# A change to a kernel

A Trainium2 kernel in raw Bass. Each change is traced through the code before it is run; then its result is given, and at the end why.

## The inputs

From the reference program:

~~~python
kernel_name = 'mk_macaron_d2_jaxref_r4_5e682b'
~~~

The reference program's inputs, by name, type and shape:

~~~text
L0_attn_x: float32 [2, 1024, 512]
L0_attn_Wq: float32 [512, 512]
L0_attn_bq: float32 [512]
L0_attn_Wk: float32 [128, 512]
L0_attn_bk: float32 [128]
L0_attn_Wv: float32 [128, 512]
L0_attn_bv: float32 [128]
L0_attn_Wo: float32 [512, 512]
L0_attn_bo: float32 [512]
L0_ffn_gate_w: float32 [512, 1536]
L0_ffn_up_w: float32 [512, 1536]
L0_ffn_down_w: float32 [1536, 512]
L0_ffn_gate_scale: float32 [1536]
L0_ffn_up_scale: float32 [1536]
L0_ffn_down_scale: float32 [512]
L1_attn_w_attn: float32 [512, 1536]
L1_attn_w_proj: float32 [512, 512]
L1_ffn_w_gate: float32 [2048, 512]
L1_ffn_w_up: float32 [2048, 512]
L1_ffn_w_down: float32 [512, 2048]
~~~

## The kernel

This version passes the check below.

~~~python
from contextlib import ExitStack
import numpy as np
import concourse.bass as bass
from concourse import mybir
F32 = mybir.dt.float32
F32R = mybir.dt.float32r
F16 = mybir.dt.float16
BF16 = mybir.dt.bfloat16
FP8 = mybir.dt.float8e4
ALU = mybir.AluOpType
ACT = mybir.ActivationFunctionType
AX = mybir.AxisListType
P = 128
BATCH, SEQ, D = 2, 1024, 512
TOK = BATCH * SEQ
NT = TOK // P
ST = SEQ // P
KT = D // P
CH = 512
NC = TOK // CH
CT = CH // P
HEADS, HD = 16, 32
HPG = P // HD
KV0 = 4
VW = 98
EPS = 1e-5
MASKED = -1e30
FP8_TRN_MAX = 240.0
FP8_FN_MAX = 448.0
NAN_SCALE = 3.4e38 / 464.0
P_SCALE_LN = float(np.log(1024.0))
class Lane:
    def __init__(self, name):
        self.name, self.ops, self.seen, self.last = name, [], {}, None
    def need(self, *tokens):
        for t in tokens:
            if isinstance(t, list):
                self.need(*t)
            elif t is not None and self.seen.get(t[0].name, 0) < t[1]:
                self.seen[t[0].name] = t[1]
                self.ops.append((None, t[0].handle, t[1]))
    def do(self, emit, *tokens, mark=None):
        self.need(*tokens)
        token = mark.up(1) if mark else None
        self.ops.append((emit, mark.handle if mark else None, 1))
        self.last = token
        return token
    def dma(self, out, in_, *tokens, mark):
        self.need(*tokens)
        token = mark.up(16)
        self.ops.append((lambda e, out=out, in_=in_: e.dma_start(out, in_), mark.handle, 16))
        return token
    def play(self, engine):
        for emit, sem, value in self.ops:
            if emit is None:
                engine.wait_ge(sem, value)
            else:
                ins = emit(engine)
                if sem is not None:
                    ins.then_inc(sem, value)
class Sem:
    def __init__(self, ctx, nc, name):
        self.name, self.handle, self.count = name, ctx.enter_context(nc.semaphore(name)), 0
    def up(self, by):
        self.count += by
        return self, self.count
class Ring:
    def __init__(self, views, free=()):
        self.views, self.free, self.at = views, [list(free) for _ in views], 0
    def take(self):
        i = self.at % len(self.views)
        self.at += 1
        return i, self.views[i], self.free[i]
class Banks:
    def __init__(self, view):
        self.view, self.n = view, view.shape[1]
        self.free, self.at = [[] for _ in range(self.n)], 0
    def take(self, width=1):
        if self.at + width > self.n:
            self.at = 0
        i = self.at
        self.at = (i + width) % self.n
        free = [t for f in self.free[i:i + width] for t in f]
        for k in range(i, i + width):
            self.free[k] = free
        return self.view[:, i:i + width, :], free
def build(nc, a, out):
    with ExitStack() as ctx:
        pe, act, dve, pool, sp = (Lane(n) for n in ("pe", "act", "dve", "pool", "sp"))
        sems = {}
        def S(name):
            if name not in sems:
                sems[name] = Sem(ctx, nc, name)
            return sems[name]
        def sbuf(scope, name, shape, dt=F32):
            return scope.enter_context(nc.sbuf_tensor(name, shape, dt))
        x = sbuf(ctx, "x", [P, NT, D])
        hA = [sbuf(ctx, f"hA_{p}", [P, KT, SEQ], F32R) for p in ("hi", "lo")]
        ident = sbuf(ctx, "ident", [P, P])
        ident_b = sbuf(ctx, "ident_b", [P, P], BF16)
        mask_q = sbuf(ctx, "mask_q", [P, P], BF16)
        mask_k = sbuf(ctx, "mask_k", [P, P], BF16)
        stats = sbuf(ctx, "stats", [P, CT, 6])
        meanvar = sbuf(ctx, "meanvar", [P, NT, 2])
        rstd = sbuf(ctx, "rstd", [P, NT])
        minus_half = sbuf(ctx, "minus_half", [P, CT])
        p_scale = sbuf(ctx, "p_scale", [P, 1])
        tmp = [sbuf(ctx, f"tmp{i}", [P, D]) for i in range(2)]
        psum = ctx.enter_context(nc.psum_tensor("psum", [P, 6, 512], F32))
        acc = ctx.enter_context(nc.psum_tensor("acc", [P, 2, 512], F32))
        slots = Banks(psum[:, :, :])
        banks = Ring([acc[:, 0, :], acc[:, 1, :]])
        tmps = Ring(tmp)
        c0 = pool.do(lambda e: e.memset(ident[:], 0.0), mark=S("const"))
        c1 = pool.do(lambda e: e.memset(ident_b[:], 0.0), mark=S("const"))
        c2 = pool.do(lambda e: e.memset(mask_q[:], 0.0), mark=S("const"))
        c3 = pool.do(lambda e: e.memset(mask_k[:], 0.0), mark=S("const"))
        pool.do(lambda e: e.memset(minus_half[:], -0.5), mark=S("const"))
        pool.do(lambda e: e.memset(p_scale[:], P_SCALE_LN), mark=S("const"))
        for t in (ident, ident_b):
            pool.do(lambda e, t=t: e.affine_select(
                out=t[:], in_=t[:], compare_op=ALU.not_equal, fill=1.0, base=0,
                pattern=[[-1, P]], channel_multiplier=1), c0, c1, c2, c3, mark=S("const"))
        pool.do(lambda e: e.affine_select(
            out=mask_q[:], in_=mask_q[:], compare_op=ALU.is_ge, fill=MASKED, base=0,
            pattern=[[-1, P]], channel_multiplier=1), mark=S("const"))
        consts = pool.do(lambda e: e.affine_select(
            out=mask_k[:], in_=mask_k[:], compare_op=ALU.is_ge, fill=MASKED, base=0,
            pattern=[[1, P]], channel_multiplier=-1), mark=S("const"))
        x_rows = a["x"].rearrange("(t p) d -> t p d", p=P)
        x_ready = [sp.dma(x[:, t, :], x_rows[t], mark=S(f"x_in{t // CT}")) for t in range(NT)]
        x_ready = [x_ready[t // CT * CT + CT - 1] for t in range(NT)]
        x_read = [None] * NT
        def mm(out_, lhsT, rhs, start, stop, skip=False):
            return lambda e: e.matmul(out_, lhsT, rhs, start=start, stop=stop,
                                      skip_group_check=skip)
        def passes(out_, terms, *tokens, mark=None):
            pe.need(*tokens)
            for n, (w, m) in enumerate(terms):
                last = n == len(terms) - 1
                t = pe.do(mm(out_, w, m, n == 0, last), mark=mark if last else None)
            return t
        HI, LO = 0, 1
        THREE = ((HI, HI), (HI, LO), (LO, HI))
        def norm_stats(c):
            for i in range(CT):
                t = c * CT + i
                st = dve.do(lambda e, i=i, t=t: e.bn_stats(stats[:, i, :], x[:, t, :]),
                            x_ready[t], S_last.get("stats"), mark=S("ln_stats"))
            for i in range(CT):
                t = c * CT + i
                ag = dve.do(lambda e, i=i, t=t: e.bn_aggr(meanvar[:, t, :], stats[:, i, :]),
                            st, mark=S("ln_stats"))
            S_last["stats"] = ag
            tiles = slice(c * CT, (c + 1) * CT)
            ve = pool.do(lambda e: e.tensor_scalar(rstd[:, tiles], meanvar[:, tiles, 1], EPS, None,
                                                   ALU.add), ag, S_last.get("rstd"), mark=S("ln_rstd"))
            rs = pool.do(lambda e: e.tensor_tensor(rstd[:, tiles], rstd[:, tiles], minus_half[:],
                                                   ALU.pow), ve, consts, mark=S("ln_rstd"))
            return rs
        S_last = {}
        def norm_tile(t, rs, h, at, h_free):
            _, buf, free = tmps.take()
            hn = dve.do(lambda e: e.tensor_scalar(buf[:], x[:, t, :], meanvar[:, t, 0:1],
                                                  rstd[:, t:t + 1], ALU.subtract, ALU.mult),
                        rs, free, mark=S("ln_out"))
            S_last["rstd"] = hn
            ps, ps_free = slots.take()
            pe.need(hn, ps_free, consts)
            for k in range(KT):
                tp = pe.do(lambda e, k=k: e.transpose(ps[:, 0, k * P:(k + 1) * P],
                                                      buf[:, k * P:(k + 1) * P], ident[:]),
                           mark=S("ln_tp") if k == KT - 1 else None)
            free[:] = [tp]
            src = ps[:, 0, :].rearrange("p (k q) -> p k q", k=KT)
            return split_psum(src, [q[:, :, at:at + P] for q in h], tp, h_free, ps_free, "ln")
        def split_psum(src, dst, ready, dst_free, src_free, tag, scale=None):
            hi = act.do(lambda e: e.activation(dst[HI], src, ACT.Copy,
                                               scale=1.0 if scale is None else scale),
                        ready, dst_free, mark=S(f"{tag}_hi"))
            hi32 = dst[HI].bitcast(F32)
            if scale is None:
                lo = dve.do(lambda e: e.tensor_tensor(dst[LO], src, hi32, ALU.subtract),
                            hi, dst_free, mark=S(f"{tag}_lo"))
            else:
                lo = dve.do(lambda e: e.scalar_tensor_tensor(dst[LO], src, scale, hi32, ALU.mult,
                                                             ALU.subtract),
                            hi, dst_free, mark=S(f"{tag}_lo"))
            src_free[:] = [lo]
            return [hi, lo]
        def ends():
            return [l.last for l in (pe, act, dve, pool) if l.last is not None]
        hA_free = [[] for _ in range(2)]
        def ffn(tag, gate_d, up_d, down_d, hidden, gw, scales, quantised):
            with ExitStack() as sc:
                begin = ends()
                groups, MT = hidden // gw, gw // P
                parts = 1 if quantised else 2
                hB = [sbuf(sc, f"{tag}hB{p}", [P, KT, SEQ], F32R) for p in range(2)]
                h = [[q[:, :, c % 2 * CH:(c % 2 + 1) * CH] for q in (hA, hB)[c // 2]]
                     for c in range(NC)]
                h_free = [hA_free[0], hA_free[1], list(begin), list(begin)]
                wn = KT * gw
                w = [[[sbuf(sc, f"{tag}w{n}{b}{p}", [P, wn], F32R) for p in range(parts)]
                      for n in range(3)] for b in range(2)]
                w_free = [list(begin), list(begin)]
                raw = Ring([sbuf(sc, f"{tag}raw{i}", [P, wn]) for i in range(2)], begin)
                act_ = [[sbuf(sc, f"{tag}a{b}{p}", [P, MT, CH], F32R) for p in range(2)]
                        for b in range(2)]
                a_free = [list(begin), list(begin)]
                silu = Ring([sbuf(sc, f"{tag}silu{i}", [P, CH]) for i in range(2)], begin)
                prod = Ring([sbuf(sc, f"{tag}prod{i}", [P, CH]) for i in range(2)], begin)
                if quantised:
                    q8 = [sbuf(sc, f"{tag}q8{i}", [P, wn], FP8) for i in range(2)]
                    qb = [sbuf(sc, f"{tag}qb{i}", [P, wn], BF16) for i in range(3)]
                    qz = sbuf(sc, f"{tag}qz", [P, wn])
                    q_free = list(begin)
                    gs = sbuf(sc, f"{tag}gs", [P, hidden // P])
                    us = sbuf(sc, f"{tag}us", [P, hidden // P])
                    ds = sbuf(sc, f"{tag}ds", [P, D])
                    dso = [sbuf(sc, f"{tag}dso{i}", [P, D]) for i in range(2)]
                    dso = Ring(dso, begin)
                    sp.dma(gs[:], scales[0], begin, mark=S("scales"))
                    sp.dma(us[:], scales[1], mark=S("scales"))
                    sc_in = sp.dma(ds[:], scales[2], mark=S("scales"))
                def load_weights(g):
                    b = g % 2
                    tokens = []
                    for n, src in enumerate((gate_d, up_d, down_d)):
                        i, rb, r_free = raw.take()
                        landed = sp.dma(rb[:], src[g], r_free, mark=S(f"raw{i}"))
                        dst = [q[:] for q in w[b][n]]
                        if quantised:
                            tokens += round_fp8(rb[:], dst[0], landed, w_free[b], r_free)
                        else:
                            hi = pool.do(lambda e, d=dst, r=rb: e.tensor_copy(d[HI], r[:]),
                                         landed, w_free[b], mark=S("w_hi"))
                            lo = pool.do(lambda e, d=dst, r=rb: e.tensor_tensor(
                                d[LO], r[:], d[HI].bitcast(F32), ALU.subtract), hi, mark=S("w_lo"))
                            r_free[:] = [lo]
                            tokens += [hi, lo]
                    return tokens
                def round_fp8(src, dst, landed, dst_free, r_free):
                    one = act.do(lambda e: e.activation(q8[0][:], src, ACT.Copy, saturate=False),
                                 landed, q_free, mark=S("q8"))
                    half = act.do(lambda e: e.activation(q8[1][:], src, ACT.Copy, scale=0.5,
                                                         saturate=False), mark=S("q8"))
                    r_free[:] = [half]
                    m = FP8_TRN_MAX
                    low = dve.do(lambda e: e.tensor_scalar(qb[0][:], q8[0][:], m, -m, ALU.min,
                                                           ALU.max), one, q_free, mark=S("q_dve"))
                    clp = dve.do(lambda e: e.tensor_scalar(qb[1][:], q8[1][:], m / 2, -m / 2,
                                                           ALU.min, ALU.max), half, mark=S("q_dve"))
                    over = pool.do(lambda e: e.tensor_tensor(qb[2][:], q8[1][:], qb[1][:],
                                                             ALU.subtract), clp, q_free,
                                   mark=S("q_pool"))
                    q = dve.do(lambda e: e.scalar_tensor_tensor(qb[0][:], qb[2][:], 2.0, qb[0][:],
                                                                ALU.mult, ALU.add), low, over,
                               mark=S("q_dve"))
                    z = dve.do(lambda e: e.tensor_scalar(qz[:], qb[0][:], NAN_SCALE, 0.0, ALU.mult,
                                                         ALU.mult), q, q_free, mark=S("q_dve"))
                    res = pool.do(lambda e: e.tensor_tensor(dst, qb[0][:], qz[:], ALU.add), z,
                                  dst_free, mark=S("q_pool"))
                    q_free[:] = [res]
                    return [res]
                def gate_up(g, c, n, w_in, h_in):
                    b, wb = n % 2, w[g % 2]
                    views = [[q[:].rearrange("p (k m) -> p k m", k=KT) for q in wb[i]]
                             for i in range(2)]
                    pairs = ((HI, HI), (HI, LO)) if quantised else THREE
                    done, late = [], None
                    for m in range(MT):
                        mt = g * MT + m
                        ps, ps_free = slots.take(2)
                        toks = []
                        for i in range(2):
                            terms = [(views[i][wp][:, k, m * P:(m + 1) * P], h[c][hp][:, k, :])
                                     for k in range(KT) for wp, hp in pairs]
                            toks.append(passes(ps[:, i, :], terms, ps_free, w_in[g % 2], h_in,
                                               mark=S("gate_up")))
                        _, s, s_free = silu.take()
                        _, pr, p_free = prod.take()
                        if quantised:
                            sl = act.do(lambda e, s=s, ps=ps, mt=mt: e.activation(
                                s[:], ps[:, 0, :], ACT.Silu, scale=gs[:, mt:mt + 1]),
                                toks[0], s_free, sc_in, mark=S("silu"))
                            pt = dve.do(lambda e, s=s, ps=ps, pr=pr, mt=mt: e.scalar_tensor_tensor(
                                pr[:], ps[:, 1, :], us[:, mt:mt + 1], s[:], ALU.mult, ALU.mult),
                                toks[1], sl, p_free, sc_in, mark=S("prod"))
                        else:
                            sl = act.do(lambda e, s=s, ps=ps: e.activation(
                                s[:], ps[:, 0, :], ACT.Silu), toks[0], s_free, mark=S("silu"))
                            pt = dve.do(lambda e, s=s, ps=ps, pr=pr: e.tensor_tensor(
                                pr[:], ps[:, 1, :], s[:], ALU.mult), toks[1], sl, p_free,
                                mark=S("prod"))
                        s_free[:] = [pt]
                        ps_free[:] = [sl, pt]
                        hi = act.do(lambda e, pr=pr, m=m: e.activation(
                            act_[b][HI][:, m, :], pr[:], ACT.Copy), pt, a_free[b], mark=S("a_hi"))
                        if late:
                            done.append(late())
                        def late(pr=pr, m=m, hi=hi, p_free=p_free):
                            lo = dve.do(lambda e: e.tensor_tensor(
                                act_[b][LO][:, m, :], pr[:], act_[b][HI][:, m, :].bitcast(F32),
                                ALU.subtract), hi, a_free[b], mark=S("a_lo"))
                            p_free[:] = [lo]
                            return lo
                    done.append(late())
                    h_free[c][:] = [toks[1]]
                    return [done[-1], hi]
                def down(g, c, n, a_in, w_in):
                    b = n % 2
                    wd = [q[:].rearrange("p (m d) -> p m d", m=MT) for q in w[g % 2][2]]
                    pairs = ((HI, HI), (LO, HI)) if quantised else THREE
                    for i in range(CT):
                        t = c * CT + i
                        _, bank, free = banks.take()
                        terms = [(act_[b][ap][:, m, i * P:(i + 1) * P], wd[wp][:, m, :])
                                 for m in range(MT) for ap, wp in pairs]
                        y = passes(bank, terms, free, a_in, w_in[g % 2], mark=S("down"))
                        if quantised:
                            _, o, o_free = dso.take()
                            ev = dve.do(lambda e, o=o, bank=bank: e.scalar_tensor_tensor(
                                o[:], bank, 0.5, ds[:], ALU.mult, ALU.mult), y, o_free, sc_in,
                                mark=S("x_add"))
                            x_ready[t] = pool.do(lambda e, t=t, o=o: e.tensor_tensor(
                                x[:, t, :], x[:, t, :], o[:], ALU.add), ev, x_ready[t], S_last.get("rstd"),
                                mark=S("x_pool"))
                            o_free[:] = [x_ready[t]]
                            free[:] = [ev]
                        else:
                            x_ready[t] = dve.do(lambda e, t=t, bank=bank: e.scalar_tensor_tensor(
                                x[:, t, :], bank, 0.5, x[:, t, :], ALU.mult, ALU.add), y,
                                x_ready[t], mark=S("x_add"))
                            free[:] = [x_ready[t]]
                    a_free[b][:] = [y]
                    w_free[g % 2][:] = [y]
                w_in = [None, None]
                w_in[0] = load_weights(0)
                h_in = [None] * NC
                def norm(c):
                    rs = norm_stats(c)
                    h_in[c] = []
                    for i in range(CT):
                        h_in[c] += norm_tile(c * CT + i, rs, h[c], i * P, h_free[c])
                norm(0)
                pending = None
                n = 0
                for g in range(groups):
                    for c in range(NC):
                        if c == 1 and g + 1 < groups:
                            w_in[(g + 1) % 2] = load_weights(g + 1)
                        a_in = gate_up(g, c, n, w_in, h_in[c])
                        if g == 0 and c + 1 < NC:
                            norm(c + 1)
                        if pending:
                            down(*pending, w_in)
                        pending = (g, c, n, a_in)
                        n += 1
                down(*pending, w_in)
        def attention(tag, wd, kv_heads, scale, bias=None):
            grouped = kv_heads < HEADS
            with ExitStack() as sc:
                begin = ends()
                wbuf = sbuf(sc, f"{tag}w", [P, 2, 4, D], F32R)
                w_free = [list(begin), list(begin)]
                raw = Ring([sbuf(sc, f"{tag}raw{i}", [P, D]) for i in range(2)], begin)
                v = sbuf(sc, f"{tag}v", [P, ST, kv_heads, VW], BF16)
                k_st = sbuf(sc, f"{tag}kst", [P, HPG, SEQ], F32R)
                q_st = sbuf(sc, f"{tag}qst", [P, HPG, SEQ], F32R)
                k_free = [list(begin) for _ in range(HPG)]
                q_free = [list(begin) for _ in range(HPG)]
                stage = {n: [sbuf(sc, f"{tag}{n}s{p}", [P, SEQ], F32R) for p in range(2)]
                         for n in "qk"}
                stage_free = {n: list(begin) for n in "qk"}
                y = sbuf(sc, f"{tag}y", [P, ST, D])
                den = sbuf(sc, f"{tag}den", [P, ST, HEADS])
                y_free = list(begin)
                negmax = sbuf(sc, f"{tag}negmax", [P, ST])
                mcol = Ring([sbuf(sc, f"{tag}mcol{i}", [P, 2 * ST]) for i in range(2)], begin)
                mrow = Ring([sbuf(sc, f"{tag}mrow{i}", [2 * ST, P]) for i in range(2)], begin)
                const_in = []
                if bias:
                    rope_d, bq_d, bk_d, bv_d, bo_d = bias
                    rope = {n: sbuf(sc, f"{tag}rope{n}", [P, SEQ]) for n in "qk"}
                    bcol = sbuf(sc, f"{tag}bcol", [P, 4 + 1 + 1])
                    bo = sbuf(sc, f"{tag}bo", [P, D])
                    sp.dma(rope["q"][:], rope_d[0], begin, mark=S("bias"))
                    sp.dma(rope["k"][:], rope_d[1], mark=S("bias"))
                    sp.dma(bcol[:, 0:4], bq_d, mark=S("bias"))
                    sp.dma(bcol[:, 4:5], bk_d, mark=S("bias"))
                    sp.dma(bcol[:, 5:6], bv_d, mark=S("bias"))
                    const_in = [sp.dma(bo[:], bo_d, mark=S("bias"))]
                ones = pool.do(lambda e: e.memset(v[:, :, :, 0:1], 1.0), begin, mark=S("ones"))
                for j in range(HPG):
                    kones = dve.do(lambda e, j=j: e.memset(k_st[3 * HD:3 * HD + 2, j, :].bitcast(F32),
                                                            1.0), begin, mark=S("k_ones"))
                def load_pieces(names, slot, at=0):
                    toks = []
                    for n, (name, dst) in enumerate(names):
                        i, rb, r_free = raw.take()
                        landed = sp.dma(rb[:], name, r_free, mark=S(f"raw{i}"))
                        hi = pool.do(lambda e, d=dst, r=rb: e.tensor_copy(d[HI], r[:]), landed,
                                     w_free[slot], mark=S("w_hi"))
                        lo = pool.do(lambda e, d=dst, r=rb: e.tensor_tensor(
                            d[LO], r[:], d[HI].bitcast(F32), ALU.subtract), hi, w_free[1 - slot],
                            mark=S("w_lo"))
                        r_free[:] = [lo]
                        toks += [hi, lo]
                    return toks
                def wide(pieces):
                    return load_pieces([(pieces[k], (wbuf[:, 0, k, :], wbuf[:, 1, k, :]))
                                        for k in range(KT)], 0)
                def narrow(q_piece, k_piece, slot):
                    pcs = [(q_piece, (wbuf[:, slot, 0, :], wbuf[:, slot, 1, :]))]
                    if k_piece is not None:
                        pcs.append((k_piece, (wbuf[:, slot, 2, :], wbuf[:, slot, 3, :])))
                    hi_lo = []
                    for name, dst in pcs:
                        i, rb, r_free = raw.take()
                        landed = sp.dma(rb[:], name, r_free, mark=S(f"raw{i}"))
                        hi = pool.do(lambda e, d=dst, r=rb: e.tensor_copy(d[HI], r[:]), landed,
                                     w_free[slot], mark=S("w_hi"))
                        lo = pool.do(lambda e, d=dst, r=rb: e.tensor_tensor(
                            d[LO], r[:], d[HI].bitcast(F32), ALU.subtract), hi, mark=S("w_lo"))
                        r_free[:] = [lo]
                        hi_lo += [hi, lo]
                    return hi_lo
                def project(slot, at, c, *needs):
                    ps, ps_free = slots.take()
                    wv = [wbuf[:, slot, at + p, :].rearrange("p (k m) -> p k m", k=KT)
                          for p in range(2)]
                    terms = [(wv[wp][:, k, :], hA[hp][:, k, c * CH:(c + 1) * CH])
                             for k in range(KT) for wp, hp in THREE]
                    t = passes(ps[:, 0, :], terms, ps_free, *needs, mark=S("proj"))
                    return ps, ps_free, t
                def stage_piece(n, g, slot, at, c, *needs):
                    ps, ps_free, t = project(slot, at, c, *needs)
                    dst = [q[:, c * CH:(c + 1) * CH] for q in stage[n]]
                    return t, lambda: stage_split(n, g, c, ps, ps_free, dst, t)
                def stage_split(n, g, c, ps, ps_free, dst, t):
                    if not bias:
                        toks = split_psum(ps[:, 0, :], dst, t, stage_free[n], ps_free, "qk",
                                          scale=scale if n == "q" else None)
                    else:
                        _, buf, free = tmps.take()
                        col = bcol[:, g:g + 1] if n == "q" else bcol[:, 4:5]
                        rp = rope[n][:, c * CH:(c + 1) * CH]
                        r = dve.do(lambda e: e.scalar_tensor_tensor(
                            buf[:], ps[:, 0, :], col, rp, ALU.add, ALU.mult), t, free, const_in,
                            mark=S("rope"))
                        ps_free[:] = [r]
                        hi = act.do(lambda e: e.activation(dst[HI], buf[:], ACT.Copy), r,
                                    stage_free[n], mark=S("qk_hi"))
                        lo = dve.do(lambda e: e.tensor_tensor(dst[LO], buf[:], dst[HI].bitcast(F32),
                                                              ALU.subtract), hi, stage_free[n],
                                    mark=S("qk_lo"))
                        free[:] = [lo]
                        toks = [hi, lo]
                    return toks
                def stack(n, j, ready):
                    st, free = (q_st, q_free) if n == "q" else (k_st, k_free)
                    order = (HI, LO, HI) if n == "q" else (HI, HI, LO)
                    for r, part in enumerate(order):
                        t = sp.dma(st[r * HD:(r + 1) * HD, j, :].bitcast(F32),
                                   stage[n][part][j * HD:(j + 1) * HD, :].bitcast(F32),
                                   ready, free[j], mark=S(f"{n}_st{j}"))
                    return t
                def v_split(t, src, heads, ready, src_free):
                    n = heads * HD
                    part = [v[:, t, :, 1 + i * HD:1 + (i + 1) * HD] for i in range(3)]
                    s = src.rearrange("p (h d) -> p h d", d=HD)
                    v1 = act.do(lambda e: e.activation(part[0], s, ACT.Copy), ready, v_free,
                                mark=S("v1"))
                    _, buf, free = tmps.take()
                    r = buf[:, 0:n].rearrange("p (h d) -> p h d", d=HD)
                    r1 = dve.do(lambda e: e.tensor_tensor(r, s, part[0], ALU.subtract), v1, free,
                                mark=S("v_rest"))
                    src_free[:] = [r1]
                    v2 = act.do(lambda e: e.activation(part[1], r, ACT.Copy), r1, v_free,
                                mark=S("v2"))
                    v3 = dve.do(lambda e: e.tensor_tensor(part[2], r, part[1], ALU.subtract), v2,
                                v_free, mark=S("v3"))
                    free[:] = [v3]
                    return [v1, v2, v3]
                v_free = []
                for b in range(BATCH):
                    wv_in = wide(wd["v"]) if not grouped else narrow(wd["v"][0], wd["k"][0], 0)
                    h_in = []
                    for c in range(2):
                        rs = norm_stats(b * 2 + c)
                        for i in range(CT):
                            h_in += norm_tile(b * ST + c * CT + i, rs, hA, (c * CT + i) * P,
                                              hA_free[c])
                    if bias:
                        for t in range(b * ST, (b + 1) * ST):
                            x_ready[t] = pool.do(lambda e, t=t: e.tensor_tensor(
                                x[:, t, :], x[:, t, :], bo[:], ALU.add), S_last["rstd"],
                                x_ready[t], const_in, mark=S("x_pool"))
                    v_in = []
                    if grouped:
                        for c in range(2):
                            ps, ps_free, t = project(0, 0, c, wv_in, h_in)
                            _, buf, free = tmps.take()
                            vb = act.do(lambda e, ps=ps, buf=buf: e.activation(
                                buf[:], ps[:, 0, :], ACT.Identity, bias=bcol[:, 5:6]), t, free,
                                const_in, mark=S("v_bias"))
                            ps_free[:] = [vb]
                            ps2, ps2_free = slots.take()
                            pe.need(vb, ps2_free)
                            for i in range(CT):
                                tp = pe.do(lambda e, i=i, ps2=ps2, buf=buf: e.transpose(
                                    ps2[:, 0, i * P:(i + 1) * P], buf[:, i * P:(i + 1) * P],
                                    ident[:]), mark=S("v_tp"))
                            free[:] = [tp]
                            for i in range(CT):
                                v_in += v_split(c * CT + i, ps2[:, 0, i * P:(i + 1) * P], kv_heads,
                                                tp, ps2_free)
                        kt, k_toks = [], []
                        for c in range(2):
                            t, split = stage_piece("k", 0, 0, 2, c, wv_in, h_in)
                            k_toks += split()
                        w_free[0][:] = [t]
                        k_in = [stack("k", j, k_toks) for j in range(HPG)]
                        stage_free["k"][:] = list(k_in)
                    else:
                        for t in range(ST):
                            ps, ps_free = slots.take()
                            terms = [(hA[hp][:, k, t * P:(t + 1) * P], wbuf[:, wp, k, :])
                                     for k in range(KT) for wp, hp in THREE]
                            tok = passes(ps[:, 0, :], terms, ps_free, wv_in, h_in, mark=S("v_mm"))
                            v_in += v_split(t, ps[:, 0, :], kv_heads, tok, ps_free)
                        w_free[0][:] = [tok]
                        w_free[1][:] = [tok]
                        k_in = [None] * HPG
                    q_in = [None] * HPG
                    q_toks, k_toks2, w_g = [], [], {}
                    def group_weights(g):
                        w_g[g] = narrow(wd["q"][g], None if grouped else wd["k"][g], g % 2)
                    def group_piece(g, i):
                        n, c = ("q", "k")[i // 2], i % 2
                        if n == "k" and grouped:
                            return
                        if i == 0:
                            q_toks.clear()
                            k_toks2.clear()
                        t, split = stage_piece(n, g, g % 2, 0 if n == "q" else 2, c, w_g[g], h_in)
                        toks = q_toks if n == "q" else k_toks2
                        late.append(lambda: toks.extend(split()))
                        w_free[g % 2][:] = [t]
                        hA_free[c][:] = [t]
                    def stack_head(j):
                        q_in[j] = stack("q", j, list(q_toks))
                        stage_free["q"][:] = stage_free["q"][-3:] + [q_in[j]]
                        if not grouped:
                            k_in[j] = stack("k", j, list(k_toks2))
                            stage_free["k"][:] = stage_free["k"][-3:] + [k_in[j]]
                    def halves(ps, width):
                        return ps[:, 0:1, 0:width] if width <= CH else ps[:, :, 0:width // 2]
                    def head_of(n):
                        g, j = n // HPG, n % HPG
                        return (HPG * j + g, j, j) if grouped else (n, j, n)
                    def row_max(n, i):
                        _, j, _ = head_of(n)
                        w_ = (i + 1) * P
                        cols = max(w_, 2 * P)
                        pieces = 1 if cols <= CH else 2
                        ps, ps_free = slots.take(pieces)
                        pe.need(ps_free, q_in[j], k_in[j], consts)
                        pw = cols // pieces
                        for z in range(pieces):
                            pe.do(mm(ps[:, z, 0:pw], q_st[0:3 * HD, j, i * P:(i + 1) * P],
                                     k_st[0:3 * HD, j, z * pw:(z + 1) * pw], True, True))
                        end = w_ - (pieces - 1) * pw
                        t = pe.do(mm(ps[:, pieces - 1, end - P:end], ident_b[:], mask_q[:], False,
                                     True, True), mark=S("s_q"))
                        mx = dve.do(lambda e: e.tensor_reduce(
                            negmax[:, i:i + 1], halves(ps, w_), AX.XY, ALU.max, negate=True), t,
                            S_last.get("negmax"), mark=S("row_max"))
                        ps_free[:] = [mx]
                        return mx
                    def max_rows(n, mx):
                        _, j, _ = head_of(n)
                        _, mc, mc_free = mcol.take()
                        hi = dve.do(lambda e: e.tensor_copy(mc[:, 0:ST].bitcast(F32R), negmax[:]),
                                    mx, mc_free, mark=S("m_split"))
                        lo = dve.do(lambda e: e.tensor_tensor(mc[:, ST:2 * ST], negmax[:],
                                                              mc[:, 0:ST], ALU.subtract), hi,
                                    mark=S("m_split"))
                        S_last["negmax"] = lo
                        return n, j, mc, mc_free, lo
                    def turn_max(n, j, mc, mc_free, lo):
                        ps, ps_free = slots.take()
                        tp = pe.do(lambda e: e.transpose(ps[0:2 * ST, 0, 0:P], mc[:], ident[:]),
                                   lo, ps_free, mark=S("m_tp"))
                        mc_free[:] = [tp]
                        i, mr, mr_free = mrow.take()
                        cp = act.do(lambda e: e.activation(mr[:], ps[0:2 * ST, 0, 0:P], ACT.Copy),
                                    tp, mr_free, mark=S("m_row"))
                        ps_free[:] = [cp]
                        for r in range(2):
                            row = q_st[3 * HD + r:3 * HD + r + 1, j, :].bitcast(F32)
                            t = sp.dma(row.rearrange("o (i q) -> o i q", q=P),
                                       mr[r * ST:(r + 1) * ST, :], cp, q_free[j],
                                       mark=S(f"m_in{n % 2}"))
                        mr_free[:] = [t]
                        m_in[n] = t
                    def exp_keys(n, jt, m_in):
                        head, j, kv = head_of(n)
                        w_ = SEQ - jt * P
                        cols = max(w_, 2 * P)
                        pieces = 1 if cols <= CH else 2
                        pw, q0 = cols // pieces, SEQ - cols
                        skip = cols - w_
                        ps, ps_free = slots.take(pieces)
                        pe.need(ps_free, m_in, kones)
                        for z in range(pieces):
                            pe.do(mm(ps[:, z, 0:pw], k_st[0:3 * HD + 2, j, jt * P:(jt + 1) * P],
                                     q_st[0:3 * HD + 2, j, q0 + z * pw:q0 + (z + 1) * pw],
                                     True, True))
                        t = pe.do(mm(ps[:, 0, skip:skip + P], ident_b[:], mask_k[:], False, True,
                                     True), mark=S("s_k"))
                        if jt == ST - 1:
                            q_free[j][:] = [t]
                            if not grouped or n // HPG == HPG - 1:
                                k_free[j][:] = [t]
                        _, e_, e_free = e32.take()
                        src = halves(ps, w_) if pieces == 2 else ps[:, 0:1, skip:skip + w_]
                        dst = e_[:, 0:w_].rearrange("p (z w) -> p z w", z=pieces)
                        ex = act.do(lambda e: e.activation(dst, src, ACT.Exp, bias=p_scale[:]),
                                    t, e_free, consts, mark=S("exp"))
                        ps_free[:] = [ex]
                        _, (eh, el), e16_free = e16.take()
                        hi = None
                        if jt in HI_ON_ACT:
                            hi = act.do(lambda e: e.activation(
                                eh[:, 0:w_].rearrange("p (z w) -> p z w", z=pieces), src, ACT.Exp,
                                bias=p_scale[:]), e16_free, mark=S("p_hi_act"))
                            ps_free[:] = [hi]
                        return n, jt, w_, e_, e_free, ex, eh, el, e16_free, hi
                    def split_exp(n, jt, w_, e_, e_free, ex, eh, el, e16_free, hi):
                        if hi is None:
                            hi = dve.do(lambda e: e.tensor_copy(eh[:, 0:w_], e_[:, 0:w_]), ex,
                                        e16_free, mark=S("p_hi_dve"))
                        lane, nm = (pool, "p_lo_pool") if jt in LO_ON_POOL else (dve, "p_lo_dve")
                        lo = lane.do(lambda e: e.tensor_tensor(el[:, 0:w_], e_[:, 0:w_],
                                                               eh[:, 0:w_], ALU.subtract), hi,
                                     e16_free, mark=S(nm))
                        e_free[:] = [lo]
                        return n, jt, eh, el, [hi, lo], e16_free
                    acc_free = banks.free
                    def times_v(n, jt, eh, el, ready, e16_free):
                        head, _, kv = head_of(n)
                        pe.need(ready, v_in, ones)
                        if jt == 0:
                            pe.need(acc_free[0], acc_free[1])
                        for i in range(jt, ST):
                            o = acc[:, i // CT, i % CT * VW:i % CT * VW + 1 + 3 * HD]
                            q = slice((i - jt) * P, (i - jt + 1) * P)
                            first = jt == 0 and i % CT == 0
                            pe.do(mm(o, eh[:, q], v[:, jt, kv, 0:1 + 3 * HD], first, False, True))
                            t = pe.do(mm(o[:, 0:1 + 2 * HD], el[:, q], v[:, jt, kv, 0:1 + 2 * HD],
                                         False, i == jt, True),
                                      mark=S("pv") if i in (CT - 1, ST - 1) or i == jt else None)
                            if i == jt and i in (CT - 1, ST - 1):
                                take_y(n, i // CT, t)
                        e16_free[:] = [t]
                    def take_y(n, bank, t):
                        head, _, _ = head_of(n)
                        o = acc[:, bank, 0:CT * VW].rearrange("p (i w) -> p i w", w=VW)
                        parts = o[:, :, 1:1 + 3 * HD].rearrange("p i (s d) -> p i d s", s=3)
                        i0 = bank * CT
                        dve.do(lambda e: e.tensor_reduce(
                            y[:, i0:i0 + CT, head * HD:(head + 1) * HD], parts, AX.X, ALU.add), t,
                            y_free, mark=S("y_take"))
                        r = dve.do(lambda e: e.tensor_copy(den[:, i0:i0 + CT, head:head + 1],
                                                           o[:, :, 0:1]), t, y_free,
                                   mark=S("y_take"))
                        acc_free[bank][:] = [r]
                        taken[0] = r
                    taken = [None]
                    heads_sc = sc.enter_context(ExitStack())
                    now = ends()
                    e32 = Ring([sbuf(heads_sc, f"{tag}e{b}{i}", [P, SEQ]) for i in range(3)], now)
                    e16 = Ring([[sbuf(heads_sc, f"{tag}e{b}{p}{i}", [P, SEQ], F16)
                                 for p in range(2)] for i in range(4)], now)
                    group_weights(0)
                    group_weights(1)
                    late = []
                    for i in range(4):
                        group_piece(0, i)
                    for step in late:
                        step()
                    late.clear()
                    for j in range(HPG):
                        stack_head(j)
                    m_in = {}
                    def row_unit(u):
                        n, i = divmod(u, ST)
                        if n < HEADS:
                            mx = row_max(n, (u - AHEAD) % ST)
                            if i == ST - 1:
                                late.append(lambda m=max_rows(n, mx): turn_max(*m))
                    for u in range(AHEAD):
                        row_unit(u)
                    late.pop()()
                    fresh, behind = [], []
                    for n in range(HEADS):
                        g, j = divmod(n, HPG)
                        for s in range(ST):
                            put_off, late[:] = late[:], []
                            row_unit(n * ST + s + AHEAD)
                            fresh.append(exp_keys(n, s, m_in[n]))
                            if len(fresh) > 1:
                                behind.append(split_exp(*fresh.pop(0)))
                            if len(behind) > 2:
                                times_v(*behind.pop(0))
                            for step in put_off:
                                step()
                            if j == 0 and g + 1 < HPG and s % 2 == 1:
                                group_piece(g + 1, s // 2)
                        while late and j == 0:
                            late.pop(0)()
                        if g + 1 < HPG:
                            stack_head(j)
                        if j == 1 and g + 2 < HPG:
                            group_weights(g + 2)
                    wo_in = wide(wd["o"])
                    behind.append(split_exp(*fresh.pop()))
                    for u in behind:
                        times_v(*u)
                    v_free[:] = [pe.last]
                    heads_sc.close()
                    proj_sc = sc.enter_context(ExitStack())
                    now = ends()
                    yT = Ring([[sbuf(proj_sc, f"{tag}yT{b}{i}{p}", [P, KT, P], F32R)
                                for p in range(2)] for i in range(2)], now)
                    rec = dve.do(lambda e: e.reciprocal(den[:], den[:]), taken[0], mark=S("recip"))
                    for t in range(ST):
                        yn = pool.do(lambda e, t=t: e.tensor_tensor(
                            y[:, t, :].rearrange("p (h d) -> p h d", d=HD),
                            y[:, t, :].rearrange("p (h d) -> p h d", d=HD),
                            den[:, t, :].unsqueeze(2).to_broadcast([P, HEADS, HD]), ALU.mult), rec,
                            mark=S("y_norm"))
                        ps, ps_free = slots.take()
                        pe.need(yn, ps_free)
                        for k in range(KT):
                            tp = pe.do(lambda e, k=k, t=t, ps=ps: e.transpose(
                                ps[:, 0, k * P:(k + 1) * P], y[:, t, k * P:(k + 1) * P], ident[:]),
                                mark=S("y_tp") if k == KT - 1 else None)
                        src = ps[:, 0, :].rearrange("p (k q) -> p k q", k=KT)
                        _, yt, yT_free = yT.take()
                        toks = split_psum(src, [q[:] for q in yt], tp, yT_free, ps_free, "y")
                        y_free[:] = [tp]
                        i, bank, free = banks.take()
                        terms = [(yt[yp][:, k, :], wbuf[:, wp, k, :])
                                 for k in range(KT) for wp, yp in THREE]
                        o = passes(bank, terms, free, toks, wo_in, mark=S("o_proj"))
                        yT_free[:] = [o]
                        tt = b * ST + t
                        x_ready[tt] = dve.do(lambda e, tt=tt, bank=bank: e.tensor_tensor(
                            x[:, tt, :], bank, x[:, tt, :], ALU.add), o, x_ready[tt],
                            S_last["rstd"], mark=S("x_add"))
                        free[:] = [x_ready[tt]]
                    w_free[0][:] = [o]
                    w_free[1][:] = [o]
                    proj_sc.close()
        AHEAD = 13
        HI_ON_ACT = (1, 3, 6)
        LO_ON_POOL = (0, 2, 4, 5, 7)
        ffn0 = ("f0", a["gate0"], a["up0"], a["down0"], 1536, 384,
                (a["gscale"], a["uscale"], a["dscale"].partition_broadcast(P)), True)
        ffn1 = ("f1", a["gate1"], a["up1"], a["down1"], 2048, 256, None, False)
        score_scale = float(1.0 / np.sqrt(np.float32(HD)))
        w0 = {n: [a[n + "0"][i] for i in range(k)] for n, k in
              (("q", 4), ("k", 1), ("v", 1), ("o", 4))}
        w1 = {n: [a[n + "1"][i] for i in range(4)] for n in "qkvo"}
        for s in STAGES:
            if s == "f0":
                ffn(ffn0[0] + str(len(sems)), *ffn0[1:])
            elif s == "f1":
                ffn(ffn1[0] + str(len(sems)), *ffn1[1:])
            elif s == "a0":
                attention("a0", w0, KV0, score_scale,
                          (a["rope"], a["bq"], a["bk"], a["bv"], a["bo"].partition_broadcast(P)))
            else:
                attention("a1", w1, HEADS, score_scale)
        out_rows = out.rearrange("(t p) d -> t p d", p=P)
        for t in range(NT):
            done = sp.dma(out_rows[t], x[:, t, :], x_ready[t], mark=S("out"))
        sp.need(done)
        with nc.Block() as block:
            block.sync(sp.play)
            block.tensor(pe.play)
            block.scalar(act.play)
            block.vector(dve.play)
            block.gpsimd(pool.play)
STAGES = ("f0", "a0", "f0", "f1", "a1", "f1")
def rope_table():
    inv = np.float32(10000.0) ** (np.float32(-2.0) * np.arange(HD // 2, dtype=np.float32)
                                  / np.float32(HD))
    theta = np.arange(SEQ, dtype=np.float32)[:, None] * inv[None, :]
    table = np.tile((np.cos(theta) + np.sin(theta)).T, (2 * HPG, 1)).astype(np.float32)
    return np.stack([table / np.sqrt(np.float32(HD)), table]).astype(np.float32)
def layouts(i):
    def gate(w, gw):
        n = w.shape[1] // gw
        return w.reshape(KT, P, n, gw).transpose(2, 1, 0, 3).reshape(n, P, KT * gw)
    def down(w, gw):
        n = w.shape[0] // gw
        return w.reshape(n, gw // P, P, D).transpose(0, 2, 1, 3).reshape(n, P, gw // P * D)
    def cols(w):
        n = w.shape[1] // P
        return w.reshape(KT, P, n, P).transpose(2, 1, 0, 3).reshape(n, P, KT * P)
    def rows(w):
        return w.reshape(KT, P, D)
    def regroup(w):
        return w.reshape(*w.shape[:-1], HPG, HPG, HD).swapaxes(-3, -2).reshape(w.shape)
    wa = i["L1_attn_w_attn"]
    return {
        "x": i["L0_attn_x"].reshape(TOK, D),
        "gate0": gate(i["L0_ffn_gate_w"], 384), "up0": gate(i["L0_ffn_up_w"], 384),
        "down0": down(i["L0_ffn_down_w"], 384),
        "gscale": i["L0_ffn_gate_scale"].reshape(-1, P).T,
        "uscale": i["L0_ffn_up_scale"].reshape(-1, P).T,
        "dscale": i["L0_ffn_down_scale"],
        "gate1": gate(i["L1_ffn_w_gate"].T, 256), "up1": gate(i["L1_ffn_w_up"].T, 256),
        "down1": down(i["L1_ffn_w_down"].T, 256),
        "q0": cols(regroup(i["L0_attn_Wq"].T)), "k0": cols(i["L0_attn_Wk"].T),
        "v0": cols(i["L0_attn_Wv"].T), "o0": rows(i["L0_attn_Wo"].T),
        "bq": regroup(i["L0_attn_bq"]).reshape(HPG, P).T, "bk": i["L0_attn_bk"].reshape(P, 1),
        "bv": i["L0_attn_bv"].reshape(P, 1), "bo": i["L0_attn_bo"],
        "q1": cols(wa[:, 0:D]), "k1": cols(wa[:, D:2 * D]), "v1": rows(wa[:, 2 * D:3 * D]),
        "o1": rows(i["L1_attn_w_proj"]),
        "rope": rope_table(),
    }
def kernel(**inputs):
    import concourse.bacc as bacc
    from concourse.bass_utils import run_bass_kernel_spmd
    arrays = {f"in_{n}": np.ascontiguousarray(v) for n, v in
              layouts({n: np.asarray(v) for n, v in inputs.items()}).items()}
    nc = bacc.Bacc("TRN2", target_bir_lowering=False, num_devices=1)
    aps = {n[3:]: nc.dram_tensor(n, v.shape, F32, kind="ExternalInput").ap() for n, v in arrays.items()}
    out = nc.dram_tensor("out", (TOK, D), F32, kind="ExternalOutput").ap()
    build(nc, aps, out)
    r = run_bass_kernel_spmd(nc, [arrays], core_ids=[0])
    return r.results[0]["out"].reshape(BATCH, SEQ, D)
~~~

## The check

Each version is built for the chip and then run in the instruction-level simulator with its race detector on. The run must end, and the outputs must be finite and agree with the reference within bounds. A version can fail by a data race, a semaphore race, a deadlock, NaN or inf, wrong values, a read of memory that it has not written, or a refusal by the build. The simulator fills memory that was never written with NaN and refuses most reads of bytes that still belong to an earlier tile. The race detector takes semaphore waits and drains, with what follows from them, as order. Queue order serves between TensorE's matmuls and transposes, except in the row-tile case below; on another engine it does not order a compute instruction's write after an earlier compute instruction's read, whatever the distance. It also counts as data races, when nothing orders them, two engines on one PSUM bank and 32-partition quadrant, reads included; two matmuls from different row tiles of one tiling mode into one bank and quadrant; and two Pool instructions in which different Q7 cores both read or both write the same 16 partitions, the cores being counted from each operand's start partition. A wait on an engine's compute instruction covers its earlier compute instructions. Most reads of SBUF or PSUM bytes last written under another tensor's name are refused, padding included.

## Change 1, to the kernel above

~~~diff
--- before.py
+++ after.py
@@ -393,8 +393,11 @@
                     const_in = [sp.dma(bo[:], bo_d, mark=S("bias"))]
                 ones = pool.do(lambda e: e.memset(v[:, :, :, 0:1], 1.0), begin, mark=S("ones"))
                 for j in range(HPG):
+                    for st in (q_st, k_st):
+                        clear = dve.do(lambda e, j=j, st=st: e.memset(
+                            st[3 * HD:P, j, :].bitcast(F32), 0.0), begin, mark=S("k_ones"))
                     kones = dve.do(lambda e, j=j: e.memset(k_st[3 * HD:3 * HD + 2, j, :].bitcast(F32),
-                                                            1.0), begin, mark=S("k_ones"))
+                                                            1.0), clear, mark=S("k_ones"))
                 def load_pieces(names, slot, at=0):
                     toks = []
                     for n, (name, dst) in enumerate(names):
@@ -464,7 +467,11 @@
                     for r, part in enumerate(order):
                         t = sp.dma(st[r * HD:(r + 1) * HD, j, :].bitcast(F32),
                                    stage[n][part][j * HD:(j + 1) * HD, :].bitcast(F32),
-                                   ready, free[j], mark=S(f"{n}_st{j}"))
+                                   ready, free[j], kones, mark=S(f"{n}_st{j}"))
+                    if n == "q":
+                        t = sp.dma(st[3 * HD:3 * HD + 2, j, :].bitcast(F32),
+                                   k_st[P - 2:P, j, :].bitcast(F32), free[j],
+                                   mark=S(f"{n}_st{j}"))
                     return t
                 def v_split(t, src, heads, ready, src_free):
                     n = heads * HD
@@ -569,8 +576,8 @@
                         pe.need(ps_free, q_in[j], k_in[j], consts)
                         pw = cols // pieces
                         for z in range(pieces):
-                            pe.do(mm(ps[:, z, 0:pw], q_st[0:3 * HD, j, i * P:(i + 1) * P],
-                                     k_st[0:3 * HD, j, z * pw:(z + 1) * pw], True, True))
+                            pe.do(mm(ps[:, z, 0:pw], q_st[:, j, i * P:(i + 1) * P],
+                                     k_st[:, j, z * pw:(z + 1) * pw], True, True))
                         end = w_ - (pieces - 1) * pw
                         t = pe.do(mm(ps[:, pieces - 1, end - P:end], ident_b[:], mask_q[:], False,
                                      True, True), mark=S("s_q"))
@@ -615,8 +622,8 @@
                         ps, ps_free = slots.take(pieces)
                         pe.need(ps_free, m_in, kones)
                         for z in range(pieces):
-                            pe.do(mm(ps[:, z, 0:pw], k_st[0:3 * HD + 2, j, jt * P:(jt + 1) * P],
-                                     q_st[0:3 * HD + 2, j, q0 + z * pw:q0 + (z + 1) * pw],
+                            pe.do(mm(ps[:, z, 0:pw], k_st[:, j, jt * P:(jt + 1) * P],
+                                     q_st[:, j, q0 + z * pw:q0 + (z + 1) * pw],
                                      True, True))
                         t = pe.do(mm(ps[:, 0, skip:skip + P], ident_b[:], mask_k[:], False, True,
                                      True), mark=S("s_k"))
~~~

### Trace

1. The diff, hunk by hunk.
   - Hunk 1: per `j`, two DVE memsets clear `q_st` and `k_st` partitions 96..127, and the `kones` memset of `k_st` rows 96..97 now waits on `clear`. Semaphore `k_ones` goes from 4 to 12 increments per attention call.
   - Hunk 2: every stack DMA also waits on `kones`. For "q" a fourth DMA copies `k_st[126:128, j, :]` to `q_st[96:98, j, :]` on semaphore `q_st{j}`.
   - Hunk 3: `row_max` contracts over all 128 partitions instead of 96.
   - Hunk 4: `exp_keys` contracts over 128 instead of 98.

2. Are the new memsets legal, and free of earlier readers? They cover `st[3 * HD:P, j, :]`, which is partitions 96..127 by 1024 fp32, through the same `.bitcast(F32)` as the old `kones`. The start is a quadrant boundary, and a memset has no inputs. They wait on `begin`, the list of the last marked instruction of PE, ACT, DVE and Pool. Before a0 these are the tail of the first ffn. Its loaded buffers are consumed by those engines before their last instructions, so its DMAs are covered too. Both buffers are allocated under these names and the memsets write through them, so after the memsets no other name wrote the bytes last.

3. Memset order on DVE, j = 0: clear q (count 1), clear k (2), `kones` (3). `clear` holds the k token, the second of the inner loop, because `for st in (q_st, k_st)` ends with `k_st`. The overlapping pair is the k clear and `kones` on rows 96..97; the wait `clear` orders it. At j = 3 the counts are 10, 11, 12, and `kones` keeps 12. Lambdas bind `j` and `st` as defaults, so the loop variables do no harm. After the loop `k_st` holds 1.0 in rows 96..97 and 0.0 in 98..127; `q_st` holds 0.0 in 96..127.

4. Does `stack` see the right `kones` and `st`? `kones` is the enclosing function's name, with the j = 3 token, so the SP wait is `k_ones` >= 12 in a0 and >= 24 in a1. A wait on a DVE instruction covers its earlier ones, so all clears are done before any stack DMA. `st` is assigned locally inside `stack`, so the outer loop's `st` does not leak in.

5. The zero source: `k_st[P - 2:P, j, :]` is rows 126..127. Who else writes them? Stack writes rows 0..95 with r = 0, 1, 2, and `kones` writes 96..97. Nothing writes 126..127 after the clear, so the copied value is 0.0 in every group and batch. The operand shapes match at [2, 1024], and both are SBUF addressed through dim 0.

6. Semaphore `q_st{j}`: four DMAs of 16 each, 64 per stack. `return t` returns the token of the fourth, which reassigns `t`, so `q_in[j]` is 64, 128, and so on. The Trainium skill's DMA page states that only the full count shows that all data landed, and that intermediate values do not say which bytes have; the waits here are on the full sums. Can the next stack's increments meet a wait meant for 64? PE waits 64 in `row_max`; the next stack of j waits `q_free[j]`, the last `exp_keys` token of the previous head in slot j, which follows. The waits by ACT and DVE through `stage_free["q"]` come before `q_toks`, on which the next stack waits as `ready`. No mixing.

7. Suspicion: `row_max` now reads `q_st` rows 96..97, which `turn_max` overwrites by DMA for the same head. Is the write after the reads? All eight `row_max` calls of head n come first: `row_unit` runs i in the order 3, 4, 5, 6, 7, 0, 1, 2 since (0 - 13) % 8 = 3. Each `mx` waits the `s_q` token, which PE raises after that unit's matmuls. `hi` in `max_rows` waits the last `mx`, `lo` waits `hi`, the transpose waits `lo`, `cp` waits `tp`, and the DMA waits `cp`. So that chain places the write after all eight readings.

8. Reverse direction: does `row_max` of head n + 4 (same j) see the old maxima instead of zeros? The fourth DMA waits `free[j]`, which is `q_free[j]`, set in `exp_keys` at jt = 7 of the previous head. PE had waited `m_in` before those reads, so the old m rows landed, were read, and only then are overwritten with zeros. `row_max` of the new head waits `q_in[j]`, the full count with the zero DMA in it. With AHEAD = 13, head n + 4 is reached in `row_unit` during head n + 2, and `stack_head(j)` is called at the end of head n, so the stack is recorded earlier. At the first group, `q_free` is `begin`, and the clear is covered by `kones`.

9. The new m DMA against the zero DMA of the same group: both write rows 96..97. The m DMA follows `cp`, which follows `row_max`, which waited the zero DMA's full count. Ordered.

10. Batch 1: `q_free[j]` carries heads 12..15 of batch 0, and `stack_head` again issues the zero copy. For a0 the k stack of batch 1 waits `k_free[j]`, set at the last group; the rows it writes are 0..95, so the ones and zeros survive. In a1 `stack("k", j)` runs per group likewise.

11. Values. In `row_max` the added terms are q = 0 times k = 1 in rows 96..97, and 0 times 0 in 98..127: the scores are unchanged. In `exp_keys` rows 96..97 give m_hi and m_lo times 1, the remaining rows give 0. No NaN reaches the array, because every one of the 128 rows of both operands has been written for all 1024 columns.

12. Hang? SP waits on DVE memsets that wait only on `begin`, recorded before anything in attention, and on `clear`, an earlier DVE memset. No cycle forms. PE order is unchanged, and the 128-row operands start at partition 0 like the `ident_b` mask matmul into the same bank, so no second row tile arises. SBUF use does not grow.

13. End of scope: the zero DMA reads `k_st`, whose bytes a later ffn reuses. PE waited that DMA's count, and `ends()` includes PE's last instruction, so the read is finished.

14. Weighing: no fault was found. The riskiest new access is `row_max` reading `q_st` rows 96..97, which `turn_max` and the zero copy rewrite. The `cp` wait closes the first, and the `free[j]` wait together with the returned fourth token closes the second. The forecast is that the check passes.

Verdict before the run: it passes the check (chance of passing: 95 in 100).

### Result

The version passed the check.

## Why change 1 passed

A near version was refused by the build:

~~~text
AssertionError: ran out of SBUF while allocating tensor a1e003 (dt.float16[128, 1024]); need 2048B, have 96B (base=229248, top=229344)
  line 853, in kernel: build(nc, aps, out)
  line 795, in build: attention("a1", w1, HEADS, score_scale)
  line 693, in attention: e16 = Ring([[sbuf(heads_sc, f"{tag}e{b}{p}{i}", [P, SEQ], F16)
  line 96, in sbuf: return scope.enter_context(nc.sbuf_tensor(name, shape, dt))
~~~

From that version to this one:

~~~diff
--- before.py
+++ after.py
@@ -379,5 +379,4 @@
                 negmax = sbuf(sc, f"{tag}negmax", [P, ST])
                 mcol = Ring([sbuf(sc, f"{tag}mcol{i}", [P, 2 * ST]) for i in range(2)], begin)
-                zeros = sbuf(sc, f"{tag}zeros", [2, SEQ])
                 mrow = Ring([sbuf(sc, f"{tag}mrow{i}", [2 * ST, P]) for i in range(2)], begin)
                 const_in = []
@@ -394,5 +393,4 @@
                     const_in = [sp.dma(bo[:], bo_d, mark=S("bias"))]
                 ones = pool.do(lambda e: e.memset(v[:, :, :, 0:1], 1.0), begin, mark=S("ones"))
-                zero = pool.do(lambda e: e.memset(zeros[:], 0.0), begin, mark=S("ones"))
                 for j in range(HPG):
                     for st in (q_st, k_st):
@@ -472,5 +470,6 @@
                                    ready, free[j], kones, mark=S(f"{n}_st{j}"))
                     if n == "q":
-                        t = sp.dma(st[3 * HD:3 * HD + 2, j, :].bitcast(F32), zeros[:], zero,
+                        t = sp.dma(st[3 * HD:3 * HD + 2, j, :].bitcast(F32),
+                                   k_st[P - 2:P, j, :].bitcast(F32), free[j],
                                    mark=S(f"{n}_st{j}"))
                     return t
~~~

The delicate point is `row_max`. It now contracts over `q_st` rows 96..97, where `turn_max` leaves a head's maxima and `k_st` holds 1.0. Each group must reset those rows to zero, and the zeros need a source. The code takes them from `k_st[P - 2:P, j, :]`: rows 126..127, cleared once and written by nothing afterwards, so no new tensor is needed. SP has already waited on `kones`, which follows the clears, and the copy's own `free[j]` covers the earlier head's reads. The returned fourth token makes PE wait for the copy.

The near version took the zeros from `zeros = sbuf(sc, f"{tag}zeros", [2, SEQ])`. A two-partition tensor still reserves its bytes on every partition: 1024 fp32, 4096 B. The message stops at `a1e003` with 96 B left and 2048 B needed. By the ring's order (`i` outside, `p` inside) `a1e013` was still to come, so 4096 B were wanted. Without `zeros` there are 96 + 4096 = 4192 B, and 96 B remain.

The deciding rule is the allocator's limit in the message, with sizes from the code. The pass does not settle behaviour on a chip; a chip run is not run.

The trace in hindsight. The forecast was right. Steps 5, 7 and 8 decide the ordering: the source rows stay zero, `cp` follows all eight `row_max` units, and the reset waits `free[j]`. Recounted, they hold: three `k_ones` increments for each of four `j` give 12, then 24; four DMAs give 64; (0 - 13) % 8 is 3; head n + 4 first reaches `row_unit` during head n + 2.

Step 12 closes space with "SBUF use does not grow", which the diff bears out, since it adds no `sbuf` call. It did not show how little room there was: the near version's message, with the sizes above, puts the spare at 96 B in a1. The result settles that the build accepts the 128-row operands and the two-row copy.

To carry over. When a change needs a small constant source in a kernel whose SBUF is nearly full, count a tensor of few partitions at its full bytes per partition in the tightest scope. If existing rows serve instead, check that nothing writes them after their clear.
